# A change to a kernel

A Trainium2 kernel in raw Bass. Each change is traced through the code before it is run; then its result is given, and at the end why.

## The inputs

From the reference program:

~~~python
kernel_name = 'mk_adj_ffn_d1_adj_r2_e9e28b'
~~~

The reference program's inputs, by name, type and shape:

~~~text
x: float32 [4096, 128]
adj: int32 [4096, 4096]
L0_gnn_weight: float32 [256, 128]
L0_gnn_bias: float32 [128]
L0_ffn_Wr: float32 [128, 8]
L0_ffn_br: float32 [8]
L0_ffn_W1: float32 [8, 128, 256]
L0_ffn_b1: float32 [8, 256]
L0_ffn_W2: float32 [8, 256, 128]
L0_ffn_b2: float32 [8, 128]
L0_ffn_gamma: float32 [128]
L0_ffn_beta: float32 [128]
~~~

## The kernel

This version passes the check below.

~~~python
import math
from contextlib import ExitStack
import concourse.bass as bass
from concourse import mybir
from concourse.alu_op_type import AluOpType as ALU
F32 = mybir.dt.float32
F32R = mybir.dt.float32r
F16 = mybir.dt.float16
I32 = mybir.dt.int32
U32 = mybir.dt.uint32
ACT = mybir.ActivationFunctionType
AX = mybir.AxisListType
def gnn_moe_kernel(nc, x, adj, gnn_weight, gnn_bias, Wr, br, W1, b1, W2, b2, gamma, beta, out):
    P = 128
    Q, L = 4, 32
    N, D = x.shape
    E, _, F = W1.shape
    T = N // P
    QS = N // Q
    NB = T // 2
    BR = QS // NB
    SPLIT = 4096.0
    EPS = 1e-5
    CAPACITY = float(math.ceil(N * 1.25 / E))
    TOPK = 2
    NC = F // P
    HC = TOPK * NC
    TC = 4
    NF = T // TC
    FW = TC * P
    LAST = NB - 1
    PEEL = 5
    with ExitStack() as ctx:
        def sb(name, shape, dt=F32):
            return ctx.enter_context(nc.sbuf_tensor(name, shape, dt))
        def sem(name):
            return ctx.enter_context(nc.semaphore(name))
        adj_raw = [sb(f"adj_raw{s}", [P, Q, 2, QS], I32) for s in range(2)]
        adj_pair = sb("adj_pair", [P, Q, QS, 2], F16)
        adj_t = [sb(f"adj_t{s}", [P, Q, L, 2 * L], F16) for s in range(2)]
        deg_part = [sb(f"deg_part{s}", [P, Q, 2]) for s in range(2)]
        deg_spread = [sb(f"deg_spread{s}", [P, 2, Q, L // 2, 2]) for s in range(2)]
        xs_parts = sb("xs_parts", [P, T, 2, D], F16)
        x_res = sb("x_res", [P, T, D])
        xs = sb("xs", [P, T, D])
        xn_hi = sb("xn_hi", [P, T * P], F32R)
        xn_lo = sb("xn_lo", [P, T * P], F32R)
        w1_hi = sb("w1_hi", [P, TOPK * F], F32R)
        w1_lo = sb("w1_lo", [P, TOPK * F], F32R)
        b1_rows = sb("b1_rows", [E * NC, P])
        b1_all = sb("b1_all", [P, E * NC])
        wg = sb("wg", [P, 2, D])
        bg_row = sb("bg_row", [1, D])
        wr = sb("wr", [P, E])
        br_all = sb("br_all", [P, E])
        gamma_all = sb("gamma_all", [P, D])
        beta_all = sb("beta_all", [P, D])
        ident = sb("ident", [P, P])
        ident16 = sb("ident16", [P, P], F16)
        lane_mask = sb("lane_mask", [P, L])
        split_const = sb("split_const", [P, P])
        neg_half = sb("neg_half", [P, 8])
        eps_const = sb("eps_const", [P, TC])
        bn6 = sb("bn6", [P, T, 6])
        mv1 = sb("mv1", [P, T, 2])
        rstd1 = sb("rstd1", [P, T])
        bn6b = sb("bn6b", [P, 2, 6])
        x2_stage = [sb(f"x2_stage{s}", [P, 2, D]) for s in range(2)]
        xn_stage = [sb(f"xn_stage{s}", [P, 2, D]) for s in range(2)]
        mv2 = [sb(f"mv2_{s}", [P, 2, 2]) for s in range(2)]
        var2 = sb("var2", [P, 2])
        rstd2 = [sb(f"rstd2_{s}", [P, 2]) for s in range(2)]
        rdeg = [sb(f"rdeg{s}", [P, 2]) for s in range(2)]
        agg_sb = sb("agg_sb", [P, 2 * P])
        xs_t = sb("xs_t", [P, 2 * P])
        col_sum = sb("col_sum", [P, NB])
        route = sb("route", [P, 24, E])
        top_idx = sb("top_idx", [P, 8], U32)
        b1_sel = sb("b1_sel", [P, TOPK, NC])
        b2_sel = sb("b2_sel", [P, D])
        free2 = adj_pair[:, :, :, :].rearrange("p k s e -> p (k s e)").bitcast(F32)
        w2_sel = free2[:, 0:HC * D].rearrange("p (k d) -> p k d", k=HC)
        free = adj_raw[0][:, :, :, :].rearrange("p k e s -> p (k e s)").bitcast(F32)
        free3 = adj_t[0][:, :, :, :].rearrange("p k b r -> p (k b r)").bitcast(F32)
        hid = [[free3[:, (s * HC + k) * FW:(s * HC + k + 1) * FW] for k in range(HC)] for s in range(2)]
        w1_all = free[:, 0:E * F]
        w2_all = free[:, E * F:E * F + E * NC * D].rearrange("p (k d) -> p k d", k=E * NC)
        b2_all = free[:, E * F + E * NC * D:E * F + E * NC * D + E * D]
        free1 = adj_raw[1][:, :, :, :].rearrange("p k e s -> p (k e s)").bitcast(F32)
        def slots(n):
            return [free1[:, (n + s) * FW:(n + s + 1) * FW].rearrange("p (t d) -> p t d", t=TC) for s in range(2)]
        skip, ysum, centred, result = slots(0), slots(2), slots(4), slots(6)
        bn6c = [sb(f"bn6c{s}", [P, TC, 6]) for s in range(2)]
        mv3 = [sb(f"mv3_{s}", [P, TC, 2]) for s in range(2)]
        var3 = [sb(f"var3_{s}", [P, TC]) for s in range(2)]
        rstd3 = [sb(f"rstd3_{s}", [P, TC]) for s in range(2)]
        bank = [ctx.enter_context(nc.psum_tensor(f"bank{i}", [P, 512], F32)) for i in range(8)]
        p_agg = [bank[0], bank[1]]
        p_xst, p_xnt, p_nb, p_self, p_deg = bank[2], bank[3], bank[4], bank[5], bank[6]
        p_logit = bank[7]
        x_in = sem("x_in")
        weights_in = sem("weights_in")
        eps_set = sem("eps_set")
        late_in = sem("late_in")
        xn2_kept = sem("xn2_kept")
        adj_in = [[sem(f"adj_in{s}_{k}") for k in range(Q)] for s in range(2)]
        consts_done = sem("consts_done")
        pool_step = sem("pool_step")
        bn1_done = sem("bn1_done")
        stats1_done = sem("stats1_done")
        rstd1_done = sem("rstd1_done")
        norm1_done = sem("norm1_done")
        high_done = sem("high_done")
        low_done = sem("low_done")
        cast_done = sem("cast_done")
        turned = sem("turned")
        spread_done = sem("spread_done")
        agg_done = sem("agg_done")
        xst_done = sem("xst_done")
        agg_copied = sem("agg_copied")
        self_done = sem("self_done")
        nb_done = sem("nb_done")
        xst_copied = sem("xst_copied")
        self_added = sem("self_added")
        x2_done = sem("x2_done")
        bn2_done = sem("bn2_done")
        stats2_done = sem("stats2_done")
        var2_done = sem("var2_done")
        rstd2_done = sem("rstd2_done")
        norm2_done = sem("norm2_done")
        xnt_done = sem("xnt_done")
        xnt_copied = sem("xnt_copied")
        xn_lo_done = sem("xn_lo_done")
        w1_ready = sem("w1_ready")
        b1_ready = sem("b1_ready")
        beta_added = sem("beta_added")
        chain = sem("chain")
        wr_scaled = sem("wr_scaled")
        b1_turned = sem("b1_turned")
        logits_done = sem("logits_done")
        exp_asked = sem("exp_asked")
        exp_done = sem("exp_done")
        sel_done = sem("sel_done")
        hid_mm_done = sem("hid_mm_done")
        gelu_done = sem("gelu_done")
        y_mm_done = sem("y_mm_done")
        skip_done = sem("skip_done")
        ysum_done = sem("ysum_done")
        bn3_done = sem("bn3_done")
        stats3_done = sem("stats3_done")
        var3_done = sem("var3_done")
        rstd3_done = sem("rstd3_done")
        centred_done = sem("centred_done")
        result_done = sem("result_done")
        stored = [sem(f"stored{s}") for s in range(2)]
        x_q = x.rearrange("(q b a) f -> q a b f", q=Q, b=T, a=L)
        out_q = out.rearrange("(q b a) f -> q a b f", q=Q, b=T, a=L)
        adj_v = adj.rearrange("(k n c e) (q s) -> n k e q c s", k=Q, n=NB, c=L, e=2, q=Q)
        block = ctx.enter_context(nc.Block())
        def live(b):
            return not isinstance(b, int) or 0 <= b < NB
        @block.sync
        def _(sp):
            for q in range(2):
                sp.dma_start(x_res[32 * q:32 * q + 32, :, :], x_q[q]).then_inc(x_in, 16)
            def load_adj(b, s, k):
                if not isinstance(b, int) or b >= 2:
                    sp.wait_ge(cast_done, 8 * b - 14 + 2 * k)
                for e in range(2):
                    sp.dma_start(adj_raw[s][:, k, e, :], adj_v[b, k, e]).then_inc(adj_in[s][k], 16)
            for b in range(2):
                for k in range(Q):
                    load_adj(b, b, k)
            with sp.Fori(2, NB - 1, 2) as b0:
                for s in range(2):
                    for k in range(Q):
                        load_adj(b0 + s, s, k)
            sp.wait_ge(cast_done, 8 * LAST)
            sp.dma_start(w1_all.rearrange("d (e f) -> d e f", e=E), W1.rearrange("e d f -> d e f"))\
              .then_inc(late_in, 16)
            sp.dma_start(w2_all, W2.rearrange("e (c f) d -> f (e c) d", c=NC)).then_inc(late_in, 16)
            sp.dma_start(b2_all, b2.rearrange("e d -> (e d)").partition_broadcast(P)).then_inc(late_in, 16)
            for f in range(NF):
                sp.wait_ge(result_done, TC * (f + 1))
                for q in range(Q):
                    sp.dma_start(out_q[q][:, TC * f:TC * f + TC, :], result[f % 2][32 * q:32 * q + 32, :, :])\
                      .then_inc(stored[f % 2], 16)
            for s in range(2):
                sp.wait_ge(stored[s], 16 * Q * NF // 2)
        @block.scalar
        def _(act):
            for q in range(2, Q):
                act.dma_start(x_res[32 * q:32 * q + 32, :, :], x_q[q]).then_inc(x_in, 16)
            for g in range(4):
                act.wait_ge(norm1_done, 8 * (g + 1))
                act.activation(xs_parts[:, 8 * g:8 * g + 8, 0, :], xs[:, 8 * g:8 * g + 8, :], ACT.Copy)\
                   .then_inc(high_done, 1)
            def cast(s, k, e):
                act.activation(adj_pair[:, k, :, e], adj_raw[s][:, k, e, :], ACT.Copy,
                               accum_out=deg_part[s][:, k, e:e + 1]).then_inc(cast_done, 1)
            def copies(g, s):
                if live(g):
                    act.wait_ge(xst_done, g + 1)
                    if not isinstance(g, int) or g >= 1:
                        act.wait_ge(self_done, g)
                    act.activation(xs_t[:, :], p_xst[:, 0:2 * P], ACT.Copy).then_inc(xst_copied, 1)
                if live(g - 1):
                    b = g - 1
                    act.wait_ge(agg_done, b + 1)
                    if not isinstance(b, int) or b >= 1:
                        act.wait_ge(nb_done, b)
                    act.activation(agg_sb[:, :].rearrange("p (h k a) -> p k h a", h=2, k=Q),
                                   p_agg[1 - s][:, 0:2 * P]
                                   .rearrange("p (k h a) -> p k h a", k=Q, h=2), ACT.Copy).then_inc(agg_copied, 1)
            def step(g, s):
                if live(g):
                    if not isinstance(g, int) or g >= 2:
                        act.wait_ge(spread_done, 2 * g - 2)
                    for k in range(Q):
                        act.wait_ge(adj_in[s][k], 16 * (g - s) + 32)
                        if not isinstance(g, int) or g >= 1:
                            act.wait_ge(turned, 4 * g - 3 + k)
                        cast(s, k, 0)
                        cast(s, k, 1)
                        if isinstance(g, int) and g == LAST and k == 2:
                            copies(g, s)
                if not isinstance(g, int) or g != LAST:
                    copies(g, s)
                if live(g - 4):
                    b = g - 4
                    act.wait_ge(xnt_done, b + 1)
                    act.activation(xn_hi[:, bass.ds(b * 2 * P, 2 * P)], p_xnt[:, 0:2 * P], ACT.Copy,
                                   accum_out=col_sum[:, bass.ds(b, 1)]).then_inc(xnt_copied, 1)
            for g in range(PEEL):
                step(g, g % 2)
            with act.Fori(PEEL, NB - 2, 2) as g0:
                for j in range(2):
                    step(g0 + j, (PEEL + j) % 2)
            for g in range(LAST, NB + 4):
                step(g, g % 2)
            act.wait_ge(exp_asked, 1)
            act.activation(route[:, 2, :], route[:, 0, :], ACT.Exp, bias=route[:, 1, 0:1],
                           accum_out=route[:, 3, 0:1]).then_inc(exp_done, 1)
            act.wait_ge(exp_asked, 2)
            act.activation(route[:, 10, :], route[:, 8, :], ACT.Exp, bias=route[:, 9, 0:1],
                           accum_out=route[:, 11, 0:1]).then_inc(exp_done, 1)
            act.wait_ge(exp_asked, 3)
            act.activation(route[:, 15, 0:TOPK], route[:, 13, 0:TOPK], ACT.Exp, bias=route[:, 14, 0:1],
                           accum_out=route[:, 16, 0:1]).then_inc(exp_done, 1)
            act.activation(route[:, 22, 0:1], neg_half[:, 0:1], ACT.Gelu)
            act.wait_ge(b1_ready, 2)
            def gelus(f, s):
                for k in range(HC):
                    act.wait_ge(hid_mm_done, HC * f + k + 1)
                    if k == 0 and (not isinstance(f, int) or f >= 2):
                        act.wait_ge(y_mm_done, TC * f - TC)
                    act.activation(hid[s][k], bank[k][:, :], ACT.Gelu, bias=b1_sel[:, k // NC, k % NC:k % NC + 1])\
                       .then_inc(gelu_done, 1)
            gelus(0, 0)
            gelus(1, 1)
            with act.Fori(2, NF - 1, 2) as f0:
                gelus(f0, 0)
                gelus(f0 + 1, 1)
        @block.gpsimd
        def _(pool):
            for dst, src in (
                    (wg[:, :, :], gnn_weight.rearrange("(h f) o -> f h o", h=2)),
                    (bg_row[0:1, :], gnn_bias.unsqueeze(0)),
                    (wr[:, :], Wr),
                    (br_all[:, :], br.partition_broadcast(P)),
                    (gamma_all[:, :], gamma.partition_broadcast(P)),
                    (beta_all[:, :], beta.partition_broadcast(P)),
                    (b1_rows[:, :], b1.rearrange("e (c f) -> (e c) f", c=NC))):
                pool.dma_start(dst, src).then_inc(weights_in, 16)
            pool.memset(ident[:, :], 0.0).then_inc(pool_step, 1)
            pool.memset(neg_half[:, :], -0.5).then_inc(pool_step, 1)
            pool.memset(eps_const[:, :], EPS).then_inc(eps_set, 1)
            pool.memset(split_const[:, :], SPLIT).then_inc(consts_done, 1)
            pool.wait_ge(pool_step, 2)
            pool.affine_select(out=ident[:, :], in_=ident[:, :], compare_op=ALU.not_equal, fill=1.0, base=0,
                               pattern=[[-1, P]], channel_multiplier=1).then_inc(consts_done, 1)
            pool.wait_ge(consts_done, 2)
            pool.tensor_copy(ident16[:, :], ident[:, :]).then_inc(consts_done, 1)
            pool.tensor_tensor(lane_mask[:, :], ident[:, 0:L], ident[:, L:2 * L], ALU.add).then_inc(pool_step, 1)
            for q in range(2, Q):
                pool.wait_ge(pool_step, q + 1)
                pool.tensor_tensor(lane_mask[:, :], lane_mask[:, :], ident[:, q * L:q * L + L], ALU.add)\
                    .then_inc(pool_step, 1)
            pool.wait_ge(pool_step, 5)
            for g in range(4):
                r = rstd1[:, 8 * g:8 * g + 8]
                pool.wait_ge(stats1_done, 8 * (g + 1))
                pool.tensor_scalar(r, mv1[:, 8 * g:8 * g + 8, 1], EPS, None, ALU.add).then_inc(pool_step, 1)
                pool.wait_ge(pool_step, 5 + 3 * g + 1)
                pool.tensor_tensor(r, r, neg_half[:, 0:8], ALU.pow).then_inc(pool_step, 1)
                pool.wait_ge(pool_step, 5 + 3 * g + 2)
                pool.tensor_scalar(r, r, SPLIT, None, ALU.mult).then_inc(pool_step, 1)
                pool.wait_ge(pool_step, 5 + 3 * g + 3)
                pool.engine_nop().then_inc(rstd1_done, 1)
            def step(g, s):
                if live(g - 3):
                    b = g - 3
                    pool.wait_ge(stats2_done, 2 * b + 2)
                    pool.tensor_tensor(var2[:, :], mv2[1 - s][:, :, 1], eps_const[:, 0:2], ALU.add).then_inc(var2_done, 1)
                    pool.wait_ge(var2_done, b + 1)
                    pool.tensor_tensor(rstd2[1 - s][:, :], var2[:, :], neg_half[:, 0:2], ALU.pow)\
                        .then_inc(rstd2_done, 1)
                if live(g):
                    pool.wait_ge(cast_done, 8 * g + 8)
                    if not isinstance(g, int) or g >= 2:
                        pool.wait_ge(self_done, g - 1)
                    for h in range(2):
                        pool.tensor_tensor(
                            deg_spread[s][:, h, :, :, :],
                            lane_mask[:, 16 * h:16 * h + 16].unsqueeze(1).unsqueeze(3).broadcast_to([P, Q, 16, 2]),
                            deg_part[s][:, :, :].unsqueeze(2).broadcast_to([P, Q, 16, 2]), ALU.mult)\
                            .then_inc(spread_done, 1)
                if live(g - 3):
                    pool.wait_ge(norm2_done, 2 * b + 2)
                    pool.tensor_copy(xs[:, bass.ds(2 * b, 2), :], xn_stage[1 - s][:, :, :]).then_inc(xn2_kept, 1)
                    pool.tensor_tensor(x_res[:, bass.ds(2 * b, 2), :], x2_stage[1 - s][:, :, :], beta_all[:, :].unsqueeze(1).broadcast_to([P, 2, D]), ALU.add)\
                        .then_inc(beta_added, 1)
            pool.wait_ge(weights_in, 16 * 7)
            pool.wait_ge(eps_set, 1)
            pool.wait_ge(low_done, 4)
            for g in range(PEEL):
                step(g, g % 2)
            with pool.Fori(PEEL, NB - 2, 2) as g0:
                for j in range(2):
                    step(g0 + j, (PEEL + j) % 2)
            step(NB - 1, 1)
            for g in range(NB, NB + 3):
                step(g, g % 2)
            def skips(f, s):
                pool.tensor_tensor(skip[s], xs[:, bass.ds(TC * f, TC), :],
                                   b2_sel[:, :].unsqueeze(1).broadcast_to([P, TC, D]), ALU.add)\
                    .then_inc(skip_done, 1)
            def rstds(f, s):
                pool.wait_ge(stats3_done, TC * (f + 1))
                pool.tensor_tensor(var3[s][:, :], mv3[s][:, :, 1], eps_const[:, :], ALU.add).then_inc(var3_done, 1)
                pool.wait_ge(var3_done, f + 1)
                pool.tensor_tensor(rstd3[s][:, :], var3[s][:, :], neg_half[:, 0:TC], ALU.pow)\
                    .then_inc(rstd3_done, 1)
            pool.wait_ge(sel_done, 1)
            pool.wait_ge(xn2_kept, NB)
            skips(0, 0)
            skips(1, 1)
            with pool.Fori(0, NF - 3, 2) as f0:
                for s in range(2):
                    rstds(f0 + s, s)
                    pool.wait_ge(ysum_done, f0 + s + 1)
                    skips(f0 + s + 2, s)
            rstds(NF - 2, 0)
            rstds(NF - 1, 1)
        @block.vector
        def _(dve):
            dve.wait_ge(x_in, 16 * Q)
            for b0 in range(0, T, 4):
                for b in range(b0, b0 + 4):
                    dve.bn_stats(bn6[:, b, :], x_res[:, b, :]).then_inc(bn1_done, 1)
                for b in range(b0, b0 + 4):
                    dve.wait_ge(bn1_done, b + 1)
                    dve.bn_aggr(mv1[:, b, :], bn6[:, b, :]).then_inc(stats1_done, 1)
            for g in range(4):
                dve.wait_ge(rstd1_done, g + 1)
                for b in range(8 * g, 8 * g + 8):
                    dve.tensor_scalar(xs[:, b, :], x_res[:, b, :], mv1[:, b, 0:1], rstd1[:, b:b + 1],
                                      ALU.subtract, ALU.mult).then_inc(norm1_done, 1)
            for g in range(4):
                dve.wait_ge(high_done, g + 1)
                dve.wait_ge(norm1_done, 8 * (g + 1))
                dve.tensor_tensor(xs_parts[:, 8 * g:8 * g + 8, 1, :], xs[:, 8 * g:8 * g + 8, :],
                                  xs_parts[:, 8 * g:8 * g + 8, 0, :], ALU.subtract).then_inc(low_done, 1)
            def turn(g, s, k):
                dve.wait_ge(cast_done, 8 * g + 2 * k + 2)
                dve.transpose(adj_t[s][:, k, :, :].rearrange("p b r -> p (b r)").bitcast(U32),
                              adj_pair[:, k, :, :].rearrange("p s e -> p (s e)").bitcast(U32)).then_inc(turned, 1)
            def self_term(b, s):
                dve.wait_ge(self_done, b + 1)
                if not isinstance(b, int) or b >= 2:
                    dve.wait_ge(beta_added, b - 1)
                dve.scalar_tensor_tensor(x2_stage[s][:, :, :], p_self[:, 0:2 * P].rearrange("p (h d) -> p h d", h=2),
                                         1.0 / SPLIT, x_res[:, bass.ds(2 * b, 2), :], ALU.mult, ALU.add)\
                   .then_inc(self_added, 1)
                dve.reciprocal(rdeg[s][:, :], p_deg[:, 0:2]).then_inc(self_added, 1)
            def residual_and_stats(b, s):
                dve.wait_ge(nb_done, b + 1)
                dve.wait_ge(self_added, 2 * b + 2)
                for h in range(2):
                    xh = x2_stage[s][:, h, :]
                    dve.scalar_tensor_tensor(xh, p_nb[:, h * P:h * P + P], rdeg[s][:, h:h + 1], xh,
                                             ALU.mult, ALU.add).then_inc(x2_done, 1)
                dve.wait_ge(x2_done, 2 * b + 2)
                for h in range(2):
                    dve.bn_stats(bn6b[:, h, :], x2_stage[s][:, h, :]).then_inc(bn2_done, 1)
            def aggregate_stats(s):
                for h in range(2):
                    dve.bn_aggr(mv2[s][:, h, :], bn6b[:, h, :]).then_inc(stats2_done, 1)
            def normalise(b, s):
                dve.wait_ge(rstd2_done, b + 1)
                dve.wait_ge(stats2_done, 2 * b + 2)
                if not isinstance(b, int) or b >= 2:
                    dve.wait_ge(xnt_done, b - 1)
                    dve.wait_ge(xn2_kept, b - 1)
                for h in range(2):
                    dve.tensor_scalar(xn_stage[s][:, h, :],
                                      x2_stage[s][:, h, :],
                                      mv2[s][:, h, 0:1], rstd2[s][:, h:h + 1],
                                      ALU.subtract, ALU.mult).then_inc(norm2_done, 1)
            def low_part(b):
                dve.wait_ge(xnt_copied, b + 1)
                cols = bass.ds(b * 2 * P, 2 * P)
                dve.tensor_tensor(xn_lo[:, cols], p_xnt[:, 0:2 * P], xn_hi[:, cols].bitcast(F32), ALU.subtract)\
                   .then_inc(xn_lo_done, 1)
            def step(g, s):
                if live(g - 3):
                    dve.wait_ge(bn2_done, 2 * g - 4)
                if live(g):
                    if not isinstance(g, int) or g >= 2:
                        dve.wait_ge(agg_done, g - 1)
                    turn(g, s, 0)
                if live(g - 3):
                    aggregate_stats(1 - s)
                if live(g):
                    turn(g, s, 1)
                    turn(g, s, 2)
                if live(g - 3):
                    normalise(g - 3, 1 - s)
                if live(g):
                    turn(g, s, 3)
                if live(g - 2):
                    residual_and_stats(g - 2, s)
                if live(g - 4):
                    low_part(g - 4)
                if live(g - 1):
                    self_term(g - 1, 1 - s)
            for g in range(PEEL):
                step(g, g % 2)
            with dve.Fori(PEEL, NB - 2, 2) as g0:
                for j in range(2):
                    step(g0 + j, (PEEL + j) % 2)
            for g in range(NB - 1, NB + 4):
                step(g, g % 2)
            links = [0]
            def link(ins):
                links[0] += 1
                ins.then_inc(chain, 1)
                dve.wait_ge(chain, links[0])
            def row(i, n=E):
                return route[:, i, 0:n]
            dve.wait_ge(weights_in, 16 * 7)
            dve.wait_ge(b1_turned, 1)
            link(dve.tensor_copy(b1_all[:, :], p_logit[:, P:P + E * NC]))
            dve.wait_ge(xnt_copied, NB)
            link(dve.reduce_sum(row(20, 1), col_sum[:, :], AX.X))
            dve.tensor_scalar(row(21), wr[:, :], row(20, 1), 1.0 / (N * SPLIT), ALU.mult, ALU.mult).then_inc(wr_scaled, 1)
            dve.wait_ge(logits_done, 1)
            link(dve.tensor_tensor(row(0), p_logit[:, 0:E], br_all[:, :], ALU.add))
            link(dve.reduce_max(row(17, 1), row(0), AX.X))
            dve.tensor_scalar(row(1, 1), row(17, 1), -1.0, None, ALU.mult).then_inc(exp_asked, 1)
            dve.wait_ge(exp_done, 1)
            link(dve.reciprocal(row(4, 1), row(3, 1)))
            link(dve.tensor_scalar(row(5), row(2), row(4, 1), None, ALU.mult))
            link(dve.tensor_scalar(row(6), row(5), float(N), None, ALU.mult))
            link(dve.reciprocal(row(7), row(6)))
            link(dve.tensor_scalar(row(18), row(7), CAPACITY, 1.0, ALU.mult, ALU.min))
            link(dve.tensor_tensor(row(8), row(5), row(18), ALU.mult))
            link(dve.reduce_max(row(17, 1), row(8), AX.X))
            dve.tensor_scalar(row(9, 1), row(17, 1), -1.0, None, ALU.mult).then_inc(exp_asked, 1)
            dve.wait_ge(exp_done, 2)
            link(dve.reciprocal(row(4, 1), row(11, 1)))
            link(dve.tensor_scalar(row(12), row(10), row(4, 1), None, ALU.mult))
            link(dve.max(row(13), row(12)))
            link(dve.max_index(top_idx[:, :], row(13), row(12)))
            dve.tensor_scalar(row(14, 1), row(13, 1), -1.0, None, ALU.mult).then_inc(exp_asked, 1)
            chosen = [dve.value_load(top_idx[0:1, k:k + 1], min_val=0, max_val=E - 1) for k in range(TOPK)]
            dve.wait_ge(late_in, 48)
            for k in range(TOPK):
                dve.tensor_copy(w1_hi[:, k * F:k * F + F], w1_all[:, bass.ds(chosen[k] * F, F)]).then_inc(w1_ready, 1)
                dve.wait_ge(w1_ready, 2 * k + 1)
                dve.tensor_tensor(w1_lo[:, k * F:k * F + F], w1_all[:, bass.ds(chosen[k] * F, F)],
                                  w1_hi[:, k * F:k * F + F].bitcast(F32), ALU.subtract).then_inc(w1_ready, 1)
            for k in range(TOPK):
                dve.tensor_copy(b1_sel[:, k, :], b1_all[:, bass.ds(chosen[k] * NC, NC)])\
                   .then_inc(b1_ready, 1)
            dve.wait_ge(exp_done, 3)
            link(dve.reciprocal(row(4, 1), row(16, 1)))
            link(dve.tensor_scalar(row(19, TOPK), row(15, TOPK), row(4, 1), None, ALU.mult))
            for k in range(TOPK):
                dve.tensor_scalar(w2_sel[:, NC * k:NC * k + NC, :], w2_all[:, bass.ds(chosen[k] * NC, NC), :],
                                  route[:, 19, k:k + 1], None, ALU.mult)
            link(dve.tensor_scalar(b2_sel[:, :], b2_all[:, bass.ds(chosen[0] * D, D)], route[:, 19, 0:1], None,
                                   ALU.mult))
            dve.scalar_tensor_tensor(b2_sel[:, :], b2_all[:, bass.ds(chosen[1] * D, D)], route[:, 19, 1:2],
                                     b2_sel[:, :], ALU.mult, ALU.add).then_inc(sel_done, 1)
            def add_up(f, s):
                dve.wait_ge(y_mm_done, TC * f + TC)
                dve.wait_ge(skip_done, f + 1)
                dve.tensor_tensor(ysum[s], bank[4 + s][:, :].rearrange("p (t d) -> p t d", t=TC), skip[s],
                                  ALU.add).then_inc(ysum_done, 1)
                dve.wait_ge(ysum_done, f + 1)
                for t in range(TC):
                    dve.bn_stats(bn6c[s][:, t, :], ysum[s][:, t, :]).then_inc(bn3_done, 1)
            def centre(f, s):
                for t in range(TC):
                    dve.bn_aggr(mv3[s][:, t, :], bn6c[s][:, t, :]).then_inc(stats3_done, 1)
                dve.wait_ge(stats3_done, TC * f + TC)
                for t in range(TC):
                    dve.scalar_tensor_tensor(centred[s][:, t, :], ysum[s][:, t, :], mv3[s][:, t, 0:1],
                                             gamma_all[:, :], ALU.subtract, ALU.mult).then_inc(centred_done, 1)
            def emit(f, s):
                dve.wait_ge(rstd3_done, f + 1)
                dve.wait_ge(centred_done, TC * f + TC)
                if not isinstance(f, int) or f >= 2:
                    dve.wait_ge(stored[s], 8 * Q * (f - s))
                for t in range(TC):
                    dve.scalar_tensor_tensor(result[s][:, t, :], centred[s][:, t, :], rstd3[s][:, t:t + 1],
                                             x_res[:, bass.ds(TC * f + t, 1), :].rearrange("p o d -> p (o d)"),
                                             ALU.mult, ALU.add).then_inc(result_done, 1)
            def pipelined(f, s):
                add_up(f, s)
                dve.wait_ge(bn3_done, TC * f + TC)
                emit(f - 1, 1 - s)
                centre(f, s)
            dve.wait_ge(beta_added, NB)
            add_up(0, 0)
            dve.wait_ge(bn3_done, TC)
            centre(0, 0)
            pipelined(1, 1)
            pipelined(2, 0)
            with dve.Fori(3, NF - 2, 2) as f0:
                pipelined(f0, 1)
                pipelined(f0 + 1, 0)
            pipelined(NF - 1, 1)
            emit(NF - 1, 1)
        @block.tensor
        def _(pe):
            pe.wait_ge(weights_in, 16 * 7)
            pe.wait_ge(consts_done, 3)
            pe.transpose(p_logit[:, P:P + E * NC], b1_rows[:, :], ident[0:E * NC, 0:E * NC]).then_inc(b1_turned, 1)
            def aggregate(g, s, tiles, k0=0, k1=Q):
                for b in tiles:
                    if isinstance(g, int) and g == 0 and b % 8 == 0:
                        pe.wait_ge(low_done, b // 8 + 1)
                    for part in range(2):
                        mm = pe.matmul(p_agg[s][:, 2 * L * k0:2 * L * k1].rearrange("p (k r) -> p k r", k=k1 - k0),
                                       xs_parts[:, b, part, :], adj_t[s][:, k0:k1, b, :],
                                       start=(b == 0 and part == 0), stop=(b == T - 1 and part == 1))
                return mm
            def turn_xs(g):
                if not isinstance(g, int) or g >= 1:
                    pe.wait_ge(xst_copied, g)
                for h in range(2):
                    for part in range(2):
                        mm = pe.matmul(p_xst[:, h * P:h * P + P],
                                       xs_parts[:, bass.ds(2 * g + h, 1), part, :].rearrange("p o d -> p (o d)"),
                                       ident16[:, :], start=(part == 0), stop=(part == 1))
                mm.then_inc(xst_done, 1)
            def own_part(g, s):
                pe.wait_ge(xst_copied, g + 1)
                if not isinstance(g, int) or g >= 1:
                    pe.wait_ge(self_added, 2 * g)
                for h in range(2):
                    pe.matmul(p_self[:, h * P:h * P + P], xs_t[:, h * P:h * P + P], wg[:, 1, :],
                              start=True, stop=False)
                    pe.matmul(p_self[:, h * P:h * P + P], split_const[0:1, :], bg_row[0:1, :],
                              start=False, stop=True)
                pe.wait_ge(spread_done, 2 * g + 2)
                for h in range(2):
                    mm = pe.matmul(p_deg[:, h:h + 1], deg_spread[s][:, h, :, :, :].rearrange("p k a e -> p (k a e)"),
                                   split_const[:, 0:1], start=True, stop=True)
                mm.then_inc(self_done, 1)
            def neighbour_part(b):
                pe.wait_ge(agg_copied, b + 1)
                if not isinstance(b, int) or b >= 1:
                    pe.wait_ge(x2_done, 2 * b)
                for h in range(2):
                    mm = pe.matmul(p_nb[:, h * P:h * P + P], agg_sb[:, h * P:h * P + P], wg[:, 0, :],
                                   start=True, stop=True)
                mm.then_inc(nb_done, 1)
            def turn_xn(b, s):
                pe.wait_ge(norm2_done, 2 * b + 2)
                if not isinstance(b, int) or b >= 1:
                    pe.wait_ge(xn_lo_done, b)
                for h in range(2):
                    mm = pe.transpose(p_xnt[:, h * P:h * P + P], xn_stage[s][:, h, :], ident[:, :])
                mm.then_inc(xnt_done, 1)
            def step(g, s):
                cut = isinstance(g, int) and LAST - 1 <= g <= LAST
                if live(g):
                    pe.wait_ge(turned, 4 * g + (2 if cut else 4))
                    if not isinstance(g, int) or g >= 2:
                        pe.wait_ge(agg_copied, g - 1)
                    if cut:
                        aggregate(g, s, range(T), 0, 2)
                    else:
                        aggregate(g, s, range(T // 2))
                if live(g - 1):
                    neighbour_part(g - 1)
                if live(g - 3):
                    turn_xn(g - 3, 1 - s)
                if live(g):
                    if cut:
                        pe.wait_ge(turned, 4 * g + 3)
                        aggregate(g, s, range(T), 2, 3)
                    own_part(g, s)
                    if not isinstance(g, int) or g < LAST:
                        turn_xs(g + 1)
                    if cut:
                        pe.wait_ge(turned, 4 * g + 4)
                        aggregate(g, s, range(T), 3, 4).then_inc(agg_done, 1)
                    else:
                        aggregate(g, s, range(T // 2, T)).then_inc(agg_done, 1)
            pe.wait_ge(low_done, 1)
            turn_xs(0)
            for g in range(PEEL):
                step(g, g % 2)
            with pe.Fori(PEEL, NB - 4, 2) as g0:
                for j in range(2):
                    step(g0 + j, (PEEL + j) % 2)
            for g in range(NB - 3, NB + 3):
                step(g, g % 2)
            pe.wait_ge(wr_scaled, 1)
            pe.matmul(p_logit[:, 0:E], split_const[:, :], route[:, 21, :], start=True, stop=True).then_inc(logits_done, 1)
            pe.wait_ge(w1_ready, 2 * TOPK)
            pe.wait_ge(xn_lo_done, NB)
            def hidden(f):
                for k in range(HC):
                    if not isinstance(f, int) or f >= 1:
                        pe.wait_ge(gelu_done, HC * f - HC + k + 1)
                    ks, cols = slice(k * P, k * P + P), bass.ds(f * FW, FW)
                    pe.matmul(bank[k][:, :], w1_hi[:, ks], xn_hi[:, cols], start=True, stop=False)
                    pe.matmul(bank[k][:, :], w1_hi[:, ks], xn_lo[:, cols], start=False, stop=False)
                    pe.matmul(bank[k][:, :], w1_lo[:, ks], xn_hi[:, cols], start=False, stop=True)\
                        .then_inc(hid_mm_done, 1)
            def combine(f, s):
                if not isinstance(f, int) or f >= 2:
                    pe.wait_ge(ysum_done, f - 1)
                pe.wait_ge(gelu_done, HC * f + HC)
                for t in range(TC):
                    for k in range(HC):
                        mm = pe.matmul(bank[4 + s][:, t * P:t * P + P], hid[s][k][:, t * P:t * P + P],
                                       w2_sel[:, k, :], start=(k == 0), stop=(k == HC - 1))
                    mm.then_inc(y_mm_done, 1)
            hidden(0)
            hidden(1)
            pe.wait_ge(sel_done, 1)
            combine(0, 0)
            hidden(2)
            combine(1, 1)
            hidden(3)
            combine(2, 0)
            with pe.Fori(3, NF - 2, 2) as f0:
                hidden(f0 + 1)
                combine(f0, 1)
                hidden(f0 + 2)
                combine(f0 + 1, 0)
            combine(NF - 1, 1)
_INS = ['x', 'adj', 'L0_gnn_weight', 'L0_gnn_bias', 'L0_ffn_Wr', 'L0_ffn_br', 'L0_ffn_W1', 'L0_ffn_b1',
        'L0_ffn_W2', 'L0_ffn_b2', 'L0_ffn_gamma', 'L0_ffn_beta']
_OUTS = [((4096, 128), 'float32')]
def kernel(**inputs):
    import numpy as _np
    import concourse.bacc as _bacc
    from concourse import mybir as _mybir
    from concourse.bass_utils import run_bass_kernel_spmd as _run
    nc = _bacc.Bacc("TRN2", target_bir_lowering=False, num_devices=1, dynamic_dma_scratch_size=8192)
    arrays, args = {}, []
    for name in _INS:
        a = _np.ascontiguousarray(inputs[name])
        arrays[f"in_{name}_dram"] = a
        args.append(nc.dram_tensor(f"in_{name}_dram", a.shape, _mybir.dt.from_np(a.dtype), kind="ExternalInput").ap())
    for i, (shape, dtype) in enumerate(_OUTS):
        dt = _mybir.dt.from_np(_np.dtype(dtype))
        args.append(nc.dram_tensor(f"out_{i}_dram", shape, dt, kind="ExternalOutput").ap())
    gnn_moe_kernel(nc, *args)
    r = _run(nc, [arrays], core_ids=[0])
    return r.results[0]["out_0_dram"]
~~~

## The check

Each version is built for the chip and then run in the instruction-level simulator with its race detector on. The run must end, and the outputs must be finite and agree with the reference within bounds. A version can fail by a data race, a semaphore race, a deadlock, NaN or inf, wrong values, a read of memory that it has not written, or a refusal by the build. The simulator fills memory that was never written with NaN and refuses most reads of bytes that still belong to an earlier tile.

## Change 1, to the kernel above

~~~diff
--- before.py
+++ after.py
@@ -96,7 +96,8 @@
         rstd3 = [sb(f"rstd3_{s}", [P, TC]) for s in range(2)]
         bank = [ctx.enter_context(nc.psum_tensor(f"bank{i}", [P, 512], F32)) for i in range(8)]
         p_agg = [bank[0], bank[1]]
-        p_xst, p_xnt, p_nb, p_self, p_deg = bank[2], bank[3], bank[4], bank[5], bank[6]
+        p_xst, p_nb, p_self, p_deg = bank[2], bank[4], bank[5], bank[5][:, 2 * P:2 * P + 2]
+        p_xnt = [bank[3][:, 0:2 * P], bank[6][:, 0:2 * P]]
         p_logit = bank[7]
         x_in = sem("x_in")
         weights_in = sem("weights_in")
@@ -198,6 +199,10 @@
             def cast(s, k, e):
                 act.activation(adj_pair[:, k, :, e], adj_raw[s][:, k, e, :], ACT.Copy,
                                accum_out=deg_part[s][:, k, e:e + 1]).then_inc(cast_done, 1)
+            def keep_high(b, s):
+                act.wait_ge(xnt_done, b + 1)
+                act.activation(xn_hi[:, bass.ds(b * 2 * P, 2 * P)], p_xnt[s], ACT.Copy,
+                               accum_out=col_sum[:, bass.ds(b, 1)]).then_inc(xnt_copied, 1)
             def copies(g, s):
                 if live(g):
                     act.wait_ge(xst_done, g + 1)
@@ -227,17 +232,18 @@
                 if not isinstance(g, int) or g != LAST:
                     copies(g, s)
                 if live(g - 4):
-                    b = g - 4
-                    act.wait_ge(xnt_done, b + 1)
-                    act.activation(xn_hi[:, bass.ds(b * 2 * P, 2 * P)], p_xnt[:, 0:2 * P], ACT.Copy,
-                                   accum_out=col_sum[:, bass.ds(b, 1)]).then_inc(xnt_copied, 1)
+                    keep_high(g - 4, s)
             for g in range(PEEL):
                 step(g, g % 2)
             with act.Fori(PEEL, NB - 2, 2) as g0:
                 for j in range(2):
                     step(g0 + j, (PEEL + j) % 2)
-            for g in range(LAST, NB + 4):
-                step(g, g % 2)
+            step(LAST, LAST % 2)
+            for b in range(NB - 4, NB - 2):
+                keep_high(b, b % 2)
+            copies(NB, NB % 2)
+            for b in range(NB - 2, NB):
+                keep_high(b, b % 2)
             act.wait_ge(exp_asked, 1)
             act.activation(route[:, 2, :], route[:, 0, :], ACT.Exp, bias=route[:, 1, 0:1],
                            accum_out=route[:, 3, 0:1]).then_inc(exp_done, 1)
@@ -407,10 +413,10 @@
                                       x2_stage[s][:, h, :],
                                       mv2[s][:, h, 0:1], rstd2[s][:, h:h + 1],
                                       ALU.subtract, ALU.mult).then_inc(norm2_done, 1)
-            def low_part(b):
+            def low_part(b, s):
                 dve.wait_ge(xnt_copied, b + 1)
                 cols = bass.ds(b * 2 * P, 2 * P)
-                dve.tensor_tensor(xn_lo[:, cols], p_xnt[:, 0:2 * P], xn_hi[:, cols].bitcast(F32), ALU.subtract)\
+                dve.tensor_tensor(xn_lo[:, cols], p_xnt[s], xn_hi[:, cols].bitcast(F32), ALU.subtract)\
                    .then_inc(xn_lo_done, 1)
             def step(g, s):
                 if live(g - 3):
@@ -426,12 +432,12 @@
                     turn(g, s, 2)
                 if live(g - 3):
                     normalise(g - 3, 1 - s)
+                if live(g - 2):
+                    residual_and_stats(g - 2, s)
                 if live(g):
                     turn(g, s, 3)
-                if live(g - 2):
-                    residual_and_stats(g - 2, s)
                 if live(g - 4):
-                    low_part(g - 4)
+                    low_part(g - 4, s)
                 if live(g - 1):
                     self_term(g - 1, 1 - s)
             for g in range(PEEL):
@@ -439,8 +445,21 @@
             with dve.Fori(PEEL, NB - 2, 2) as g0:
                 for j in range(2):
                     step(g0 + j, (PEEL + j) % 2)
-            for g in range(NB - 1, NB + 4):
-                step(g, g % 2)
+            step(LAST, LAST % 2)
+            for b in range(NB - 3, NB):
+                s = b % 2
+                dve.wait_ge(bn2_done, 2 * b + 2)
+                aggregate_stats(s)
+                if b == NB - 2:
+                    self_term(LAST, LAST % 2)
+                    low_part(NB - 4, NB % 2)
+                normalise(b, s)
+                if b + 1 < NB:
+                    if b == NB - 2:
+                        low_part(NB - 3, 1 - NB % 2)
+                    residual_and_stats(b + 1, 1 - s)
+            for b in range(NB - 2, NB):
+                low_part(b, b % 2)
             links = [0]
             def link(ins):
                 links[0] += 1
@@ -580,10 +599,10 @@
                 mm.then_inc(nb_done, 1)
             def turn_xn(b, s):
                 pe.wait_ge(norm2_done, 2 * b + 2)
-                if not isinstance(b, int) or b >= 1:
-                    pe.wait_ge(xn_lo_done, b)
-                for h in range(2):
-                    mm = pe.transpose(p_xnt[:, h * P:h * P + P], xn_stage[s][:, h, :], ident[:, :])
+                if not isinstance(b, int) or b >= 2:
+                    pe.wait_ge(xn_lo_done, b - 1)
+                for h in range(2):
+                    mm = pe.transpose(p_xnt[s][:, h * P:h * P + P], xn_stage[s][:, h, :], ident[:, :])
                 mm.then_inc(xnt_done, 1)
             def step(g, s):
                 cut = isinstance(g, int) and LAST - 1 <= g <= LAST
@@ -606,6 +625,8 @@
                     own_part(g, s)
                     if not isinstance(g, int) or g < LAST:
                         turn_xs(g + 1)
+                    else:
+                        turn_xn(g - 2, s)
                     if cut:
                         pe.wait_ge(turned, 4 * g + 4)
                         aggregate(g, s, range(T), 3, 4).then_inc(agg_done, 1)
@@ -618,14 +639,18 @@
             with pe.Fori(PEEL, NB - 4, 2) as g0:
                 for j in range(2):
                     step(g0 + j, (PEEL + j) % 2)
-            for g in range(NB - 3, NB + 3):
+            for g in range(NB - 3, NB):
                 step(g, g % 2)
+            turn_xn(NB - 2, NB % 2)
+            neighbour_part(LAST)
+            turn_xn(LAST, LAST % 2)
             pe.wait_ge(wr_scaled, 1)
             pe.matmul(p_logit[:, 0:E], split_const[:, :], route[:, 21, :], start=True, stop=True).then_inc(logits_done, 1)
-            pe.wait_ge(w1_ready, 2 * TOPK)
             pe.wait_ge(xn_lo_done, NB)
             def hidden(f):
                 for k in range(HC):
+                    if isinstance(f, int) and f == 0 and k % NC == 0:
+                        pe.wait_ge(w1_ready, 2 * (k // NC) + 2)
                     if not isinstance(f, int) or f >= 1:
                         pe.wait_ge(gelu_done, HC * f - HC + k + 1)
                     ks, cols = slice(k * P, k * P + P), bass.ds(f * FW, FW)
~~~

### Trace

1. Hunks in diff order.
 - Banks: `p_deg` moves from bank 6 to bank 5 columns 256:258, beside `p_self` (0:256). `p_xnt` becomes two views, bank 3 and bank 6, columns 0:256.
 - Scalar: `keep_high(b, s)` replaces the inline copy. The tail becomes step(15), keep_high 12, 13, copies(16), keep_high 14, 15.
 - Vector: `low_part(b, s)` takes a slot. `residual_and_stats(g-2)` moves ahead of `turn(g, s, 3)`. The tail is hand-ordered for b = 13, 14, 15.
 - Tensor: `turn_xn` waits `xn_lo_done >= b-1` for b >= 2. Step 15 gains `turn_xn(13, 1)`. The tail is turn_xn(14), neighbour_part(15), turn_xn(15).
 - `w1_ready` is waited in hidden(0) at k % NC == 0.
 Constants: N = 4096, T = 32, NB = 16, LAST = 15. `bank[k]` with `bank[4 + s]` gives HC <= 4.

2. Is sharing bank 5 safe? In `own_part` each `p_self` half is opened and closed before the next start. The two `p_deg` matmuls start only after both halves are closed. `first_mm` clears bits over the bank and leaves data, as the Trainium skill's PSUM page states, so the finished sums stay. No later matmul accumulates onto them.

3. Bank 5 across engines: the vector reads of `p_self` and `p_deg` follow `self_done >= b+1`, which the last `p_deg` matmul increments. The next `own_part(g)` waits `self_added >= 2g`, and the reciprocal of g-1 is increment 2g. Both reads precede the new writes. In the last phase, combine(1) writes bank 5 after self_term(15), which hidden's `xn_lo_done >= 16` covers.

4. Slot parity. PE step(g, s) calls turn_xn(g-3, 1-s): g = 5 gives b = 2, slot 0. ACT keep_high(g-4, s): g = 6 gives b = 2, slot 0. low_part(g-4, s) uses slot 0 too. The tail uses b % 2: 12 and 14 slot 0, 13 and 15 slot 1. `turn_xn(g - 2, s)` at g = 15 is b = 13, slot 1. All agree.

5. Is the weaker wait enough? turn_xn(b) overwrites what b-2 left. `xn_lo_done >= b-1` means low_part(b-2) finished, and that followed `xnt_copied >= b-1`, so the scalar read is finished as well. For b = 0, 1 the banks are fresh. The vector read of one bank and the PE write then use different banks (3 and 6).

6. Moved residual, middle trip g = 7: residual(5) waits `nb_done >= 6`, from neighbour_part(5) in PE step 6. That needs `agg_copied >= 6`, from ACT copies(6), and step 6's turns. Nothing there needs turn(7,3). `bn6b` was last read by aggregate_stats(4), and normalise(4) waits `stats2_done >= 10` first, so the overwrite is ordered even with turn 3 gone from between them. x2_stage[1] is the residual slot while normalise(4) reads slot 0.

7. Could g = 15 form a cycle? residual(13) wants nb_done 14, from PE step 14, after agg_copied 14 from copies(14). Turn(15,3) wants cast_done 128; ACT issues copies(15) before that cast, needing xst_done 16, self_done 15, agg_done 15 and nb_done 14. All come from PE step 14, whose own_part needs self_added 28 (vector step 14) and spread_done 30. PE step 14 needs turned up to 60 only. No edge returns to vector step 15.

8. PE step 15: turned 62; neighbour_part(14) needs agg_copied 15; turn_xn(12) needs norm2_done 26 and xn_lo_done 11 (low_part(10), vector step 14). own_part(15) needs self_added 30 from the end of vector step 15. That end passes low_part(11), needing xnt_copied 12; keep_high(11) closes ACT's step 15 and waits xnt_done 12, from PE step 14. Then turn_xn(13) needs norm2_done 28 and xn_lo_done 12, and the final aggregate gives agg_done 16.

9. Vector tail b = 13: bn2_done 28, aggregate; pool step 16 gives rstd2_done 14; normalise(13) needs xnt_done 12 and xn2_kept 12, so norm2_done reaches 28 without PE's step 15 additions. residual(14) waits nb_done 15 and self_added 30, both available; x2_done becomes 30.

10. b = 14: bn2_done 30, aggregate. self_term(15) needs self_done 16, which PE increments before its turn_xn(13), and beta_added 14. The latter is pool's read of x2_stage[1] for b = 13, after norm2_done 28, so writing x2_stage[1] is safe. low_part(12) needs xnt_copied 13: keep_high(12) after xnt_done 13. normalise(14) needs pool step 17, xnt_done 13 and xn2_kept 13. low_part(13) needs xnt_copied 14, from keep_high(13) after xnt_done 14. Neither depends on PE's turn_xn(14).

11. ACT runs keep_high(13) before copies(16). PE does turn_xn(13) before the aggregate for agg_done 16, so this order agrees. copies(16, 0) reads p_agg[1], the bank of 15, and waits nb_done 15. PE turn_xn(14) wants norm2_done 30 and xn_lo_done 13, then neighbour_part(15) wants agg_copied 16 and x2_done 30. residual(15) wants nb_done 16. This progresses.

12. b = 15: bn2_done 32; pool step 18 gives rstd2_done 16; normalise(15) needs xnt_done 14 and xn2_kept 14. turn_xn(15) needs norm2_done 32 and xn_lo_done 14, which low_part(13) supplied. keep_high(14), (15) then low_part(14), (15) reach xn_lo_done 16. Counts: xnt_done, xnt_copied and xn_lo_done all end at 16, norm2_done at 32, nothing skipped or doubled.

13. Tail reuse of small buffers: before residual(15) writes `bn6b`, normalise(14) waited stats2_done 30. `rdeg[1]` is rewritten by self_term(15); its reader residual(13) was followed by a wait on x2_done 28. mv2[1] is rewritten at b = 15; pool's read for 13 precedes rstd2_done 14 and normalise(13)'s reads precede norm2_done 28, behind beta_added 14.

14. `w1_ready`: order is hi0 = 1, lo0 = 2, hi1 = 3, lo1 = 4, one engine in queue order. Could hi1 meet the wait for 2 before lo0? VectorE is strict FIFO, and lo0 is ahead of hi1, so 2 is lo0. For NC = 2, k = 0, 1 use columns 0:256 (expert 0), and k = 2 waits for 4 before columns 256:512. Later calls follow.

15. hidden(0) writes banks 0 to 3: bank 0/1 reads ended by agg_copied 16, bank 2 by xst_copied 16, bank 3 by xn_lo_done 16. Bank 6 is not reused. Operands are PSUM reads by ACT and DVE with one PSUM input each, and fp32 transposes of 1 KiB per partition inside a bank; all legal.

16. Weighing: no fault found. The riskiest access is the early `turn_xn` overwriting `p_xnt[s]`, with the reordered tail as the place for a cycle. `pe.wait_ge(xn_lo_done, b - 1)` closes the first, and the counts in steps 8 to 12 are met in order. The forecast is a pass.

Verdict before the run: it passes the check (chance of passing: 90 in 100).

### Result

The version passed the check.

## Why change 1 passed

A near version failed with a data race:

~~~text
PsumBankConflict: PSUM bank conflict (core 0): PE WRITE(bank3) and the earlier Activation READ(bank3) both use PSUM bank 3, partitions 0-31, and nothing orders them: the earlier instruction is Activation instruction #56 and engine PE is only synchronized with Activation instructions through #55.
Prior Instruction I-350 : ACT Activation wait:S[xnt_done]>=1 out=[dt.float32r@xn_hi_set:[[4096, 128], [1, 256]], dt.float32@col_sum_set:[[16, 128], [1, 1]]] in=[dt.float32@bank3_set:[[512, 128], [1, 256]], 0, 1, 0] func=ActivationFunctionType.Copy  update:S[xnt_copied]++1
[cut]
~~~

From that version to this one:

~~~diff
--- before.py
+++ after.py
@@ -97,6 +97,6 @@
         bank = [ctx.enter_context(nc.psum_tensor(f"bank{i}", [P, 512], F32)) for i in range(8)]
         p_agg = [bank[0], bank[1]]
-        p_xst, p_nb, p_self, p_deg = bank[2], bank[4], bank[5], bank[6]
-        p_xnt = [bank[3][:, 2 * P * s:2 * P * s + 2 * P] for s in range(2)]
+        p_xst, p_nb, p_self, p_deg = bank[2], bank[4], bank[5], bank[5][:, 2 * P:2 * P + 2]
+        p_xnt = [bank[3][:, 0:2 * P], bank[6][:, 0:2 * P]]
         p_logit = bank[7]
         x_in = sem("x_in")
~~~

The easiest place to break is `turn_xn`. Its wait is now `pe.wait_ge(xn_lo_done, b - 1)`, and only for b >= 2, so `turn_xn(1)` may write while `keep_high(0)` and `low_part(0)` still read the previous block. The old wait, `xn_lo_done >= b` from b = 1, forced those reads to finish first.

What makes the weaker wait sound is `p_xnt = [bank[3][:, 0:2 * P], bank[6][:, 0:2 * P]]`: consecutive blocks use different banks. Block b shares its bank only with blocks of its own parity, the latest of them b-2, whose vector read is counted by `xn_lo_done >= b-1`, and that read itself followed the scalar copy.

The near version cut both slots out of bank 3. Its message names Activation I-350, waiting `xnt_done>=1` and reading bank 3, which is `keep_high(0)`, against an unordered PE write of bank 3, likely `turn_xn(1)`. The columns are disjoint, yet the message calls it a bank conflict. The Trainium skill's PSUM page gives the same rule: engines must be kept apart by bank and quadrant, not by address.

Bank 6 became free because `p_deg` moved to `bank[5][:, 2 * P:2 * P + 2]`. That is sound because its matmuls follow the closed `p_self` groups, and the next `own_part` waits `self_added >= 2 * g`.

The trace in hindsight. The forecast was right. Step 5 decided it: it paired the wait on `b - 1` with the use of banks 3 and 6. Steps 2 and 3 closed the cost of that choice, the shared bank 5. The recounts hold: `turn_xn(12)` needs `xn_lo_done` 11, `own_part(15)` needs `self_added` 30, and the tail ends at `xn_lo_done` 16. The pass settles, for the simulator, the doubts about a cycle in the reordered tail and about the races in bank 5; behaviour on a chip is not run. No step rested on left-out lines.

To carry over. When a PSUM buffer is doubled and its reuse wait is loosened by one block, check that the two slots lie in different banks, not merely in different columns, and that any tensor moved to free a bank is ordered with its new neighbour.
